# First full version of the perceiver block in raw Bass: folded projections, split-precision cross-attention, causal self-attention and a top-2 expert layer, on per-engine instruction queues with generated waits

A Trainium2 kernel in raw Bass, reviewed for correctness before it was run.

## The reference

~~~python
import numpy as np
import jax
import jax.numpy as jnp
def _softmax(x, axis=-1):
    return jax.nn.softmax(x, axis=axis)
def _gelu(x):
    return jax.nn.gelu(x, approximate=True)
def _silu(x):
    return jax.nn.silu(x)
def _sigmoid(x):
    return jax.nn.sigmoid(x)
def _layernorm(x, axis=-1, eps=1e-05):
    m = jnp.mean(x, axis=axis, keepdims=True)
    v = jnp.var(x, axis=axis, keepdims=True)
    return (x - m) / jnp.sqrt(v + eps)
def _scatter_add(tgt, idx, src, axis=0):
    return tgt.at[idx].add(src)
def _segment_sum(src, seg, n):
    return jax.ops.segment_sum(src, seg, n)
kernel_name = 'mk_perceiver_d1_seqx_r2_31ae89'
def setup_inputs(seed: int=0):
    np.random.seed(seed)
    _w = jnp.asarray
    def _rec_inputs():
        import jax
        import jax.numpy as jnp
        _rk = jax.random.key(seed)
        x = -0.0003929 + 0.9999 * jax.random.normal(jax.random.fold_in(_rk, 1), (16, 128, 512), jnp.float32)
        _lenS = 128 - jax.random.randint(jax.random.fold_in(_rk, 7), (16,), 0, max(1, 128 // 4) + 1, jnp.int32)
        _lenS2 = 2048 - jax.random.randint(jax.random.fold_in(_rk, 8), (16,), 0, max(1, 2048 // 4) + 1, jnp.int32)
        _ctx_1024P = jax.random.normal(jax.random.fold_in(_rk, 11), (16, 16, 512), jnp.float32)
        _ctx_1024c = jax.random.dirichlet(jax.random.fold_in(_rk, 511), 0.3 * jnp.ones((16,), jnp.float32), (16, 2048))
        _ctx_1024t = jnp.einsum('bsk,bkd->bsd', _ctx_1024c, _ctx_1024P)
        _ctx_1024t = _ctx_1024t * jax.lax.rsqrt(jnp.mean(jnp.square(_ctx_1024t)) + 1e-12) * 0.953939
        ctx_1024 = 4.13588e-05 + 0.999923 * (_ctx_1024t + 0.3 * jax.random.normal(jax.random.fold_in(_rk, 611), (16, 2048, 512), jnp.float32))
        return (x, ctx_1024)
    x, ctx_1024 = _rec_inputs()
    def _L0_xattn_setup():
        import jax, jax.numpy as jnp
        import numpy as np
        key = jax.random.key(seed)
        k1, k2 = jax.random.split(key)
        B, L, V, D = (8, 1024, 512, 512)
        hidden_states = jax.random.normal(k1, (B, L, D), dtype=jnp.float32)
        visual_hidden_state = jax.random.normal(k2, (B, V, D), dtype=jnp.float32)
        return {'hidden_states': hidden_states, 'visual_hidden_state': visual_hidden_state}
    _L0_xattn_all = _L0_xattn_setup()
    _L0_xattn_in = {k: v for k, v in _L0_xattn_all.items() if k in ()}
    del _L0_xattn_all
    def _L0_attn_setup():
        import jax, jax.numpy as jnp
        import numpy as np
        import math
        B, T, C = (2, 1024, 512)
        H, L = (16, 64)
        DH = C // H
        DHE = DH // 2
        THETA = 10000.0
        def _rope_cache(t, dim):
            inv_freq = 1.0 / THETA ** (jnp.arange(0, dim, 2, dtype=jnp.float32) / dim)
            freqs = jnp.arange(t, dtype=jnp.float32)[:, None] * inv_freq[None, :]
            emb = jnp.concatenate((freqs, freqs), axis=-1)
            return (jnp.cos(emb), jnp.sin(emb))
        def _apply_rope(x, cos, sin):
            x1 = x[..., 0::2]
            x2 = x[..., 1::2]
            rot = jnp.stack((-x2, x1), axis=-1).reshape(x.shape)
            return x * cos[None, None] + rot * sin[None, None]
        key = jax.random.key(seed)
        ks = jax.random.split(key, 10)
        s = 0.02
        return {'x': jax.random.normal(ks[0], (B, T, C), jnp.float32), 'Wq_down': jax.random.normal(ks[1], (C, H * L), jnp.float32) * s, 'Wk_down': jax.random.normal(ks[2], (C, H * L), jnp.float32) * s, 'Wv_down': jax.random.normal(ks[3], (C, H * L), jnp.float32) * s, 'Wq_up_c': jax.random.normal(ks[4], (L, DHE), jnp.float32) * s, 'Wq_up_e': jax.random.normal(ks[5], (L, DHE), jnp.float32) * s, 'Wk_up_c': jax.random.normal(ks[6], (L, DHE), jnp.float32) * s, 'Wk_up_e': jax.random.normal(ks[7], (L, DHE), jnp.float32) * s, 'Wv_up': jax.random.normal(ks[8], (L, DH), jnp.float32) * s, 'Wc': jax.random.normal(ks[9], (C, C), jnp.float32) * s}
    _L0_attn_all = _L0_attn_setup()
    _L0_attn_in = {k: v for k, v in _L0_attn_all.items() if k in ('Wq_down', 'Wk_down', 'Wv_down', 'Wq_up_c', 'Wq_up_e', 'Wk_up_c', 'Wk_up_e', 'Wv_up', 'Wc')}
    del _L0_attn_all
    def _L0_ffn_setup():
        import jax, jax.numpy as jnp
        import numpy as np
        B, L, H = (8, 1024, 512)
        E, K, R = (8, 2, 64)
        def _gates(cls_tok, Wr):
            logits = cls_tok @ Wr.T
            top_vals, top_idx = jax.lax.top_k(logits, K)
            neg_inf = jnp.full_like(logits, -jnp.inf)
            rows = jnp.arange(logits.shape[0])[:, None]
            masked = neg_inf.at[rows, top_idx].set(top_vals)
            return jax.nn.softmax(masked, axis=-1)
        key = jax.random.key(seed)
        k1, k2, k3, k4 = jax.random.split(key, 4)
        x = jax.random.normal(k1, (B, L, H), dtype=jnp.float32)
        Wr = jax.random.normal(k2, (E, H), dtype=jnp.float32) * (1.0 / np.sqrt(H))
        A = jax.random.normal(k3, (E, R, H), dtype=jnp.float32) * (1.0 / np.sqrt(H))
        Bw = jax.random.normal(k4, (E, H, R), dtype=jnp.float32) * (1.0 / np.sqrt(R))
        return {'x': x, 'Wr': Wr, 'A': A, 'Bw': Bw}
    _L0_ffn_all = _L0_ffn_setup()
    _L0_ffn_in = {k: v for k, v in _L0_ffn_all.items() if k in ('Wr', 'A', 'Bw')}
    del _L0_ffn_all
    return {'x': x, 'ctx_1024': ctx_1024, 'L0_attn_Wq_down': _L0_attn_in['Wq_down'], 'L0_attn_Wk_down': _L0_attn_in['Wk_down'], 'L0_attn_Wv_down': _L0_attn_in['Wv_down'], 'L0_attn_Wq_up_c': _L0_attn_in['Wq_up_c'], 'L0_attn_Wq_up_e': _L0_attn_in['Wq_up_e'], 'L0_attn_Wk_up_c': _L0_attn_in['Wk_up_c'], 'L0_attn_Wk_up_e': _L0_attn_in['Wk_up_e'], 'L0_attn_Wv_up': _L0_attn_in['Wv_up'], 'L0_attn_Wc': _L0_attn_in['Wc'], 'L0_ffn_Wr': _L0_ffn_in['Wr'], 'L0_ffn_A': _L0_ffn_in['A'], 'L0_ffn_Bw': _L0_ffn_in['Bw']}
def reference(x, ctx_1024, L0_attn_Wq_down, L0_attn_Wk_down, L0_attn_Wv_down, L0_attn_Wq_up_c, L0_attn_Wq_up_e, L0_attn_Wk_up_c, L0_attn_Wk_up_e, L0_attn_Wv_up, L0_attn_Wc, L0_ffn_Wr, L0_ffn_A, L0_ffn_Bw):
    import jax
    import jax.numpy as jnp
    def _L0_xattn_ref(hidden_states, visual_hidden_state):
        import jax, jax.numpy as jnp
        import numpy as np
        scores = jnp.einsum('bld,bvd->blv', hidden_states, visual_hidden_state)
        probs = jax.nn.softmax(scores, axis=-1)
        return jnp.einsum('blv,bvd->bld', probs, visual_hidden_state)
    def _L0_attn_ref(x, Wq_down, Wk_down, Wv_down, Wq_up_c, Wq_up_e, Wk_up_c, Wk_up_e, Wv_up, Wc):
        import jax, jax.numpy as jnp
        import numpy as np
        import math
        B, T, C = (2, 1024, 512)
        H, L = (16, 64)
        DH = C // H
        DHE = DH // 2
        THETA = 10000.0
        def _rope_cache(t, dim):
            inv_freq = 1.0 / THETA ** (jnp.arange(0, dim, 2, dtype=jnp.float32) / dim)
            freqs = jnp.arange(t, dtype=jnp.float32)[:, None] * inv_freq[None, :]
            emb = jnp.concatenate((freqs, freqs), axis=-1)
            return (jnp.cos(emb), jnp.sin(emb))
        def _apply_rope(x, cos, sin):
            x1 = x[..., 0::2]
            x2 = x[..., 1::2]
            rot = jnp.stack((-x2, x1), axis=-1).reshape(x.shape)
            return x * cos[None, None] + rot * sin[None, None]
        b, t, c = x.shape
        q_lat = (x @ Wq_down).reshape(b, t, H, L)
        k_lat = (x @ Wk_down).reshape(b, t, H, L)
        v_lat = (x @ Wv_down).reshape(b, t, H, L)
        q_c = jnp.einsum('bthl,ld->bhtd', q_lat, Wq_up_c)
        q_e = jnp.einsum('bthl,ld->bhtd', q_lat, Wq_up_e)
        k_c = jnp.einsum('bthl,ld->bhtd', k_lat, Wk_up_c)
        k_e = jnp.einsum('bthl,ld->bhtd', k_lat, Wk_up_e)
        v = jnp.einsum('bthl,ld->bhtd', v_lat, Wv_up)
        cos, sin = _rope_cache(t, DHE)
        q = jnp.concatenate([q_c, _apply_rope(q_e, cos, sin)], axis=-1)
        k = jnp.concatenate([k_c, _apply_rope(k_e, cos, sin)], axis=-1)
        scale = 1.0 / math.sqrt(DH)
        scores = jnp.einsum('bhqd,bhkd->bhqk', q, k) * scale
        causal = jnp.tril(jnp.ones((t, t), dtype=bool))
        scores = jnp.where(causal[None, None], scores, -jnp.inf)
        att = jax.nn.softmax(scores, axis=-1)
        y = jnp.einsum('bhqk,bhkd->bhqd', att, v)
        y = y.transpose(0, 2, 1, 3).reshape(b, t, c)
        return y @ Wc
    def _L0_ffn_ref(x, Wr, A, Bw):
        import jax, jax.numpy as jnp
        import numpy as np
        B, L, H = (8, 1024, 512)
        E, K, R = (8, 2, 64)
        def _gates(cls_tok, Wr):
            logits = cls_tok @ Wr.T
            top_vals, top_idx = jax.lax.top_k(logits, K)
            neg_inf = jnp.full_like(logits, -jnp.inf)
            rows = jnp.arange(logits.shape[0])[:, None]
            masked = neg_inf.at[rows, top_idx].set(top_vals)
            return jax.nn.softmax(masked, axis=-1)
        gates = _gates(x[:, 0, :], Wr)
        mid = jnp.einsum('blh,erh->belr', x, A)
        expert_out = jnp.einsum('belr,ehr->belh', mid, Bw)
        weighted = jnp.einsum('be,belh->blh', gates, expert_out)
        return x + weighted
    x = x + _L0_xattn_ref(_layernorm(x, axis=-1), ctx_1024)
    x = x + _L0_attn_ref(_layernorm(x, axis=-1), L0_attn_Wq_down, L0_attn_Wk_down, L0_attn_Wv_down, L0_attn_Wq_up_c, L0_attn_Wq_up_e, L0_attn_Wk_up_c, L0_attn_Wk_up_e, L0_attn_Wv_up, L0_attn_Wc)
    x = x + _L0_ffn_ref(_layernorm(x, axis=-1), L0_ffn_Wr, L0_ffn_A, L0_ffn_Bw)
    return x
_drawn_inputs = setup_inputs
def setup_inputs(seed=0):
    import zlib
    import numpy as np
    out = dict(_drawn_inputs(seed))
    spreads = {}
    factors = {'L0_attn_Wq_down': 8.0,
     'L0_attn_Wk_down': 8.0,
     'L0_attn_Wv_down': 8.0,
     'L0_attn_Wq_up_c': 8.0,
     'L0_attn_Wq_up_e': 8.0,
     'L0_attn_Wk_up_c': 8.0,
     'L0_attn_Wk_up_e': 8.0,
     'L0_attn_Wc': 8.0}
    for name, (base, spread) in spreads.items():
        noise = np.random.default_rng([zlib.crc32(name.encode()), seed]).standard_normal(out[name].shape)
        drawn = base * np.exp(spread * noise) if base else spread * noise
        out[name] = jnp.asarray(drawn.astype(out[name].dtype))
    for name, factor in factors.items():
        out[name] = (out[name] * factor).astype(out[name].dtype)
    return out
~~~

## The kernel

A first version; none has passed the check yet.

The kernel runs all sixteen batches on one core. It streams the context in both layouts and splits it into high and low float32r parts, so that three fast matmuls stand in for one float32 product. The down and up projections are folded once at setup, and self-attention uses a block-diagonal key matrix and three bf16 parts for probabilities and values. Every engine has an ordered queue and one semaphore, and each instruction names the events it needs. The tail of batch b-1 is interleaved with the cross-attention of batch b through generators.

~~~python
import numpy as np
import concourse.bass as bass
from concourse import mybir
from contextlib import ExitStack
F32, F32R, BF16, U32 = mybir.dt.float32, mybir.dt.float32r, mybir.dt.bfloat16, mybir.dt.uint32
ALU, ACT, AX = mybir.AluOpType, mybir.ActivationFunctionType, mybir.AxisListType
P = 128
NB, T, D, S = 16, 128, 512, 2048
H, L, DH = 16, 64, 32
DHE = DH // 2
E, R = 8, 64
KD = D // P
NCH = S // 512
HG = H // 4
PIECE = 1024
NPT = 8
RAW, SPLIT = 6, 5
VW = 3 * DH + 1
EPS = 1e-5
MASK = -1e30
class Lane:
    def __init__(self, sem, step=1):
        self.sem, self.step, self.count, self.queue, self.waited = sem, step, 0, [], {}
    def do(self, make, *after, signal=True):
        waits = []
        for lane, value in filter(None, after):
            if self.waited.get(lane, 0) < value:
                self.waited[lane] = value
                waits.append((lane.sem, value))
        self.queue.append((waits, make, signal))
        self.count += signal
        return (self, self.count) if signal else None
    def play(self, eng):
        for waits, make, signal in self.queue:
            for sem, value in waits:
                eng.wait_ge(sem, value)
            made = make(eng)
            if signal:
                made.then_inc(self.sem, 1)
class Loads:
    def __init__(self, sem):
        self.sem, self.count = sem, 0
    def load(self, lane, make, *after):
        self.count += 16
        sem = self.sem
        lane.do(lambda e: make(e).then_inc(sem, 16), *after, signal=False)
        return (self, self.count)
def perceiver(nc, x, ctxT, ctx, wdT, wup_c, wup_e, wup_v, wc, wrT, expA, expB, cos_t, sin_t, mask_t, ident_t,
              slot_t, out):
    with ExitStack() as stack:
        def sb(name, shape, dt=F32):
            return stack.enter_context(nc.sbuf_tensor(name, shape, dt))
        def ps(name, shape, dt=F32):
            return stack.enter_context(nc.psum_tensor(name, shape, dt))
        def sem(name):
            return stack.enter_context(nc.semaphore(name))
        raw = sb("ctx_raw", [P, RAW, PIECE])
        hi = sb("ctx_high", [P, SPLIT, PIECE], F32R)
        lo = sb("ctx_low", [P, SPLIT, PIECE], F32R)
        prob = sb("cross_prob", [P, S])
        pT_hi = sb("cross_probT_high", [P, 2, 512], F32R)
        pT_lo = sb("cross_probT_low", [P, 2, 512], F32R)
        w_hi = sb("wqkv_high", [P, KD, 3 * D], F32R)
        w_lo = sb("wqkv_low", [P, KD, 3 * D], F32R)
        wc_hi = sb("wc_high", [P, KD, D], F32R)
        wc_lo = sb("wc_low", [P, KD, D], F32R)
        x_in = sb("x_in", [P, 2, D])
        x1 = sb("x1", [P, D])
        xn = sb("x_normed", [P, D])
        xn1 = sb("x_normed_first", [P, D])
        q1_hi = sb("cross_qT_high", [P, 2, D], F32R)
        q1_lo = sb("cross_qT_low", [P, 2, D], F32R)
        t_hi = sb("tokensT_high", [P, D], F32R)
        t_lo = sb("tokensT_low", [P, D], F32R)
        qk = sb("qk_roped", [P, 2, D])
        rope_b = sb("rope_scratch", [P, 2 * H, DHE])
        qT = sb("qT", [P, D])
        kbd = sb("kT_block_diagonal", [P, HG, 512])
        vp = sb("v_parts", [P, H, VW], BF16)
        v_res = sb("v_residue", [P, D])
        sc = sb("self_scores", [P, 2, 512])
        p_part = sb("self_probT_parts", [P, 2, 3, 512], BF16)
        p_res = sb("self_probT_residue", [P, 512])
        y = sb("y", [P, D])
        ya = sb("expert_A", [P, KD, 2 * R])
        yb = sb("expert_B", [P, D])
        midT = sb("midT", [P, T])
        wr = sb("wrT", [P, KD, E])
        cosb = sb("rope_cos", [P, DHE])
        sinb = sb("sin_signed", [P, DHE])
        mask = sb("causal_mask", [P, T])
        ident = sb("identity", [P, P])
        slot = sb("second_expert", [P, 2])
        powm = sb("minus_half", [P, 1])
        st = sb("stats", [P, 3, 16])
        cmax = sb("cross_chunk_max", [P, NCH])
        nmax = sb("cross_neg_max", [P, 1])
        rsum = sb("cross_row_sums", [P, NCH])
        rinv = sb("cross_row_inverse", [P, 2])
        smax = sb("self_max", [P, 2, 4])
        sinv = sb("self_sum_inverse", [P, 4])
        top = sb("gate_top", [P, 8])
        topi = sb("gate_index", [P, 8], U32)
        gt = sb("gate_scratch", [P, 8])
        bank_s = [ps(f"bank_scores{i}", [P, 512]) for i in range(2)]
        bank_t = [ps(f"bank_transposed{i}", [P, 512]) for i in range(2)]
        bank_o = ps("bank_cross_out", [P, 512])
        bank_a = ps("banks_self", [P, 3, 512])
        pe, act, dve, pool, sp = (Lane(sem(n)) for n in ("pe", "act", "dve", "pool", "sp"))
        setup_loads = Loads(sem("setup_loads"))
        down_loads = [Loads(sem(f"down_loads{j}")) for j in range(3)]
        piece_loads = [Loads(sem(f"piece_loads{i}")) for i in range(RAW)]
        x_loads = [Loads(sem(f"x_loads{i}")) for i in range(2)]
        expert_loads = Loads(sem("expert_loads"))
        stores = Loads(sem("stores"))
        def f32(ap):
            return ap.bitcast(F32)
        def hi_lo(src, high, low, *after):
            e_hi = act.do(lambda e: e.activation(high, src, ACT.Copy), *after)
            return dve.do(lambda e: e.tensor_tensor(low, src, f32(high), ALU.subtract), e_hi, *after)
        def mm(o, a, b, start, stop, *after, signal=False, **kw):
            return pe.do(lambda e: e.matmul(o, a, b, start=start, stop=stop, **kw), *after, signal=signal)
        def transpose4(bank, tiles, *after):
            for i, tile in enumerate(tiles):
                ev = pe.do(lambda e, i=i, tile=tile: e.transpose(bank[:, i * P:(i + 1) * P], tile, ident[:, :]),
                           *after, signal=i == 3)
            return ev
        class Ring:
            def __init__(self, bufs):
                self.bufs, self.free, self.n = bufs, [None] * len(bufs), -1
            def take(self):
                self.n += 1
                self.i = self.n % len(self.bufs)
                return self.i, self.bufs[self.i], self.free[self.i]
        ring_t = Ring([b[:, :] for b in bank_t])
        ring_s = Ring([b[:, :] for b in bank_s])
        ring_a = Ring([bank_a[:, i, :] for i in range(3)])
        ring_p = Ring([0, 1])
        ring_sc = Ring([0, 1])
        ring_pp = Ring([0, 1])
        def load(dst, src, *after):
            return setup_loads.load(sp, lambda e: e.dma_start(dst, src), *after)
        stage = prob[:, :].rearrange("p (k n) -> p k n", k=KD)
        up = sc[:, 0, 0:192].rearrange("p (j n) -> p j n", j=3)
        z_up = dve.do(lambda e: e.memset(sc[:, :, :], 0.0))
        z_kbd = dve.do(lambda e: e.memset(kbd[:, :, :], 0.0))
        c_pow = dve.do(lambda e: e.memset(powm[:, :], -0.5))
        one_vp = dve.do(lambda e: e.memset(vp[:, :, 3 * DH:VW], 1.0))
        load(ident[:, :], ident_t)
        load(x_in[:, 0, :], x[0])
        load(cosb[:, :], cos_t)
        load(sinb[:, :], sin_t)
        load(mask[:, :], mask_t)
        load(slot[:, :], slot_t)
        load(wr[:, :, :], wrT)
        for g in range(2):
            rows = slice(g * L, (g + 1) * L)
            for j in range(2):
                load(up[rows, j, g * DH:g * DH + DHE], wup_c[j], z_up)
                load(up[rows, j, g * DH + DHE:(g + 1) * DH], wup_e[j])
            load(up[rows, 2, g * DH:(g + 1) * DH], wup_v)
        consts = load(stage, wc.rearrange("(k p) n -> p k n", p=P))
        wc_split = hi_lo(stage, wc_hi[:, :, :], wc_lo[:, :, :], consts)
        pieces = {}
        sent = [0]
        raw_free, split_free = [None] * RAW, [None] * SPLIT
        def send_piece():
            n = sent[0]
            if n >= NB * 2 * NPT:
                return
            sent[0] += 1
            b, i = divmod(n, 2 * NPT)
            src = ctxT[b, i] if i < NPT else ctx[b, i - NPT]
            r = n % RAW
            pieces[n] = piece_loads[r].load(sp, lambda e: e.dma_start(raw[:, r, :], src), raw_free[r])
        def split_piece(n):
            r, s = n % RAW, n % SPLIT
            natural = n % (2 * NPT) >= NPT
            e_hi = act.do(lambda e: e.activation(hi[:, s, :], raw[:, r, :], ACT.Copy), pieces[n], split_free[s])
            lane = pool if natural else dve
            e_lo = lane.do(lambda e: e.tensor_tensor(lo[:, s, :], raw[:, r, :], f32(hi[:, s, :]), ALU.subtract),
                           pieces[n], split_free[s], e_hi)
            raw_free[r] = e_lo
            send_piece()
            split_done[n] = (e_hi, e_lo)
        split_done = {}
        split_next = [0]
        def split_ahead(upto):
            while split_next[0] < min(upto, NB * 2 * NPT):
                split_piece(split_next[0])
                split_next[0] += 1
        def next_piece(use):
            assert use < split_next[0]
            return use % SPLIT, split_done[use]
        stat_free = [None] * 3
        def layernorm(which, src, dst, ready, *dst_free):
            s = st[:, which, :]
            a = dve.do(lambda e: e.bn_stats(s[:, 0:6], src), ready, stat_free[which])
            a = dve.do(lambda e: e.bn_aggr(s[:, 8:10], s[:, 0:6]), a)
            a = dve.do(lambda e: e.tensor_scalar(s[:, 10:11], s[:, 9:10], EPS, None, ALU.add), a)
            a = pool.do(lambda e: e.tensor_tensor(s[:, 11:12], s[:, 10:11], powm[:, :], ALU.pow), a, c_pow)
            a = dve.do(lambda e: e.tensor_scalar(dst, src, s[:, 8:9], s[:, 11:12], ALU.subtract, ALU.mult), a, *dst_free)
            stat_free[which] = a
            return a
        def chunks(t):
            return [t[:, c * P:(c + 1) * P] for c in range(KD)]
        x_ready = {0: consts}
        cross_q = {}
        xn1_free = [None]
        q1_free = [None, None]
        x_free = [None, None]
        def prepare_query(b):
            i = b % 2
            if b:
                x_ready[b] = x_loads[i].load(sp, lambda e: e.dma_start(x_in[:, i, :], x[b]), x_free[i])
            n = layernorm(0, x_in[:, i, :], xn1[:, :], x_ready[b], xn1_free[0])
            k, bank, free = ring_t.take()
            t = transpose4(bank, chunks(xn1), n, free, consts)
            xn1_free[0] = t
            ring_t.free[k] = hi_lo(bank, q1_hi[:, i, :], q1_lo[:, i, :], t, q1_free[i])
            cross_q[b] = ring_t.free[k]
        cross_out = {}
        prob_free, x1_free, o_free = [wc_split], [None], [None]
        def cross_attention(b):
            i, base = b % 2, b * 2 * NPT
            maxes = []
            for c in range(NCH):
                split_ahead(base + 2 * c + 4)
                k, bank, free = ring_s.take()
                for half in range(2):
                    n = base + 2 * c + half
                    s, (e_hi, e_lo) = next_piece(n)
                    for j in range(2):
                        kk = 2 * half + j
                        th, tl = hi[:, s, j * 512:(j + 1) * 512], lo[:, s, j * 512:(j + 1) * 512]
                        qh, ql = (q[:, i, kk * P:(kk + 1) * P] for q in (q1_hi, q1_lo))
                        mm(bank, qh, th, kk == 0, False, cross_q[b], free, e_hi)
                        mm(bank, qh, tl, False, False, e_lo)
                        last = mm(bank, ql, th, False, kk == 3, signal=j == 1)
                    split_free[s] = last
                q1_free[i] = last
                ring_s.free[k] = dve.do(lambda e, bank=bank, c=c: e.tensor_scalar(
                    prob[:, c * 512:(c + 1) * 512], bank, 1.0, None, ALU.mult, ALU.max,
                    accum_out=cmax[:, c:c + 1]), last, prob_free[0])
                maxes.append(ring_s.free[k])
                yield
            m = dve.do(lambda e: e.tensor_reduce(nmax[:, :], cmax[:, :], AX.X, ALU.max, negate=True), maxes[-1],
                       prob_free[0])
            exps = [act.do(lambda e, c=c: e.activation(
                prob[:, c * 512:(c + 1) * 512], prob[:, c * 512:(c + 1) * 512], ACT.Exp, bias=nmax[:, :],
                accum_out=rsum[:, c:c + 1]), m, o_free[0]) for c in range(NCH)]
            split_ahead(base + NPT + 2)
            yield
            r = dve.do(lambda e: e.tensor_reduce(rinv[:, 0:1], rsum[:, :], AX.X, ALU.add), exps[-1], o_free[0])
            r = dve.do(lambda e: e.reciprocal(rinv[:, 1:2], rinv[:, 0:1]), r)
            def transpose_probs(g):
                k, bank, free = ring_t.take()
                t = transpose4(bank, chunks(prob[:, g * 512:(g + 1) * 512]), exps[g], free)
                j, slot_, pfree = ring_p.take()
                ring_t.free[k] = hi_lo(bank, pT_hi[:, j, :], pT_lo[:, j, :], t, pfree)
                return j, ring_t.free[k], t
            ahead = transpose_probs(0)
            for g in range(NCH):
                split_ahead(base + NPT + 2 * g + 4)
                j, ready, t = ahead
                if g + 1 < NCH:
                    ahead = transpose_probs(g + 1)
                yield
                for half in range(2):
                    s, (e_hi, e_lo) = next_piece(base + NPT + 2 * g + half)
                    for u in range(2):
                        tile = 2 * half + u
                        vh, vl = hi[:, s, u * 512:(u + 1) * 512], lo[:, s, u * 512:(u + 1) * 512]
                        ph, pl = (p[:, j, tile * P:(tile + 1) * P] for p in (pT_hi, pT_lo))
                        first, end = g == 0 and tile == 0, g == NCH - 1 and tile == 3
                        mm(bank_o[:, :], ph, vh, first, False, ready, e_hi, o_free[0])
                        mm(bank_o[:, :], ph, vl, False, False, e_lo)
                        last = mm(bank_o[:, :], pl, vh, False, end, signal=u == 1)
                    split_free[s] = last
                ring_p.free[j] = last
            prob_free[0] = t
            o = dve.do(lambda e: e.scalar_tensor_tensor(x1[:, :], bank_o[:, :], rinv[:, 1:2], x_in[:, i, :],
                                                        ALU.mult, ALU.add), last, r, x1_free[0])
            o_free[0] = x_free[i] = cross_out[b] = o
            yield
        qk_free = qT_free = kbd_free = vp_free = t_free = xn_free = y_free = None
        heads = lambda ap: ap.rearrange("p (h d) -> p h d", d=DH)
        def project(banks, w_high, w_low, ready, *after):
            for c in range(KD):
                sh, sl = t_hi[:, c * P:(c + 1) * P], t_lo[:, c * P:(c + 1) * P]
                for st_, w in ((sh, w_high), (sh, w_low), (sl, w_high)):
                    for j, bank in enumerate(banks):
                        ev = mm(bank, st_, w[:, c, j * D:(j + 1) * D], c == 0 and st_ is sh and w is w_high,
                                c == KD - 1 and st_ is sl, ready, *after,
                                signal=c == KD - 1 and st_ is sl)
            return ev
        free = {}
        def self_attention_and_ffn(b):
            n = layernorm(1, x1[:, :], xn[:, :], cross_out[b], free.get("xn"))
            k, bank, bfree = ring_t.take()
            t = transpose4(bank, chunks(xn), n, bfree)
            free["xn"] = t
            tok = ring_t.free[k] = hi_lo(bank, t_hi[:, :], t_lo[:, :], t, free.get("t"))
            yield
            takes = [ring_a.take() for _ in range(3)]
            banks = [bk for _, bk, _ in takes]
            order = [i for i, _, _ in takes]
            done = project(banks, w_hi, w_lo, tok, folded, *[f for _, _, f in takes])
            free["t"] = done
            qb, kb, vb = banks
            for j, bk in ((0, qb), (1, kb)):
                src, dst = heads(bk), heads(qk[:, j, :])
                e_c = act.do(lambda e, src=src, dst=dst: e.activation(dst[:, :, 0:DHE], src[:, :, 0:DHE], ACT.Copy),
                             done, free.get("qk"))
                half = rope_b[:, j * H:(j + 1) * H, :]
                pair = lambda ap: ap.rearrange("p h (i two) -> p h i two", two=2)
                cos_b = cosb[:, :].unsqueeze(1).to_broadcast([P, H, DHE])
                sn = sinb[:, :].rearrange("p (i two) -> p i two", two=2)
                swaps = []
                for a in range(2):
                    swaps.append(dve.do(lambda e, a=a, src=src, half=half, sn=sn: e.tensor_tensor(
                        pair(half)[:, :, :, a], pair(src[:, :, DHE:DH])[:, :, :, 1 - a],
                        sn[:, :, a].unsqueeze(1).to_broadcast([P, H, DHE // 2]), ALU.mult),
                        e_c, free.get("rope")))
                e_m = dve.do(lambda e, src=src, dst=dst, cos_b=cos_b: e.tensor_tensor(
                    dst[:, :, DHE:DH], src[:, :, DHE:DH], cos_b, ALU.mult), e_c, free.get("qk"))
                ring_a.free[order[j]] = e_m
                e_r = dve.do(lambda e, dst=dst, half=half: e.tensor_tensor(
                    dst[:, :, DHE:DH], dst[:, :, DHE:DH], half, ALU.add), e_m, *swaps)
            free["rope"] = roped = e_r
            part = lambda i: vp[:, :, i * DH:(i + 1) * DH]
            a = act.do(lambda e: e.activation(part(2), heads(vb), ACT.Copy), done, free.get("vp"))
            a2 = ring_a.free[order[2]] = dve.do(lambda e: e.tensor_tensor(heads(v_res[:, :]), heads(vb), part(2),
                                                                        ALU.subtract), a, free.get("v_res"))
            a = act.do(lambda e: e.activation(part(1), heads(v_res[:, :]), ACT.Copy), a2, free.get("vp"))
            v_ready = pool.do(lambda e: e.tensor_tensor(part(0), heads(v_res[:, :]), part(1), ALU.subtract),
                              a, a2, free.get("vp"))
            free["v_res"] = v_ready
            yield
            k, bank, bfree = ring_t.take()
            t = transpose4(bank, chunks(qk[:, 0, :]), roped, e_c, bfree)
            q_ready = ring_t.free[k] = act.do(lambda e, bank=bank: e.activation(qT[:, :], bank, ACT.Copy), t,
                                              free.get("qT"))
            k, bank, bfree = ring_t.take()
            t = transpose4(bank, chunks(qk[:, 1, :]), bfree)
            free["qk"] = t
            for h in range(4):
                rows = slice(h * DH, (h + 1) * DH)
                k_ready = act.do(lambda e, h=h, rows=rows, bank=bank: e.activation(
                    kbd[rows, :, h * T:(h + 1) * T], bank[rows, :].rearrange("p (g t) -> p g t", g=HG), ACT.Copy),
                    t, free.get("kbd"), z_kbd)
            ring_t.free[k] = k_ready
            yield
            scale = DH ** -0.5
            def scores(g):
                i, bank, bfree = ring_a.take()
                e = mm(bank, qT[:, g * P:(g + 1) * P], kbd[:, g, :], True, True, q_ready, k_ready, bfree, signal=True)
                free["qT"] = free["kbd"] = e
                j, _, sfree = ring_sc.take()
                s3 = sc[:, j, :].rearrange("p (h t) -> p h t", h=4)
                a = ring_a.free[i] = dve.do(lambda en, s3=s3, bank=bank: en.tensor_tensor(
                    s3, bank.rearrange("p (h t) -> p h t", h=4),
                    mask[:, :].unsqueeze(1).to_broadcast([P, 4, T]), ALU.add), e, sfree)
                a = dve.do(lambda en, s3=s3, j=j: en.tensor_reduce(smax[:, j, :], s3, AX.X, ALU.max), a, sfree)
                a = pool.do(lambda en, s3=s3, j=j: en.tensor_tensor(
                    s3, s3, smax[:, j, :].unsqueeze(2).to_broadcast([P, 4, T]), ALU.subtract), a)
                a = act.do(lambda en, j=j: en.activation(sc[:, j, :], sc[:, j, :], ACT.Exp, scale=scale), a)
                return j, a
            def probs_transposed(j, ready):
                k, bank, bfree = ring_t.take()
                t = transpose4(bank, chunks(sc[:, j, :]), ready, bfree)
                ring_sc.free[j] = t
                m, _, pfree = ring_pp.take()
                hi_, mid_, lo_ = (p_part[:, m, i, :] for i in range(3))
                a = act.do(lambda e: e.activation(hi_, bank, ACT.Copy), t, pfree)
                b_ = ring_t.free[k] = dve.do(lambda e: e.tensor_tensor(p_res[:, :], bank, hi_, ALU.subtract), a,
                                             free.get("p_res"))
                c_ = act.do(lambda e: e.activation(mid_, p_res[:, :], ACT.Copy), b_)
                d_ = pool.do(lambda e: e.tensor_tensor(lo_, p_res[:, :], mid_, ALU.subtract), c_, b_)
                free["p_res"] = d_
                return m, d_
            def values(g, m, ready):
                i, bank, bfree = ring_a.take()
                for h in range(4):
                    for part_ in range(3):
                        o = bank[:, h * VW + part_ * DH:(h + 1) * VW]
                        e = mm(o, p_part[:, m, part_, h * T:(h + 1) * T], vp[:, 4 * g + h, part_ * DH:VW],
                               part_ == 0, part_ == 2, ready, v_ready, one_vp, bfree,
                               signal=h == 3 and part_ == 2)
                ring_pp.free[m] = e
                free["vp"] = e
                o4 = bank[:, 0:4 * VW].rearrange("p (h n) -> p h n", n=VW)
                y3 = heads(y[:, g * P:(g + 1) * P])
                r1 = dve.do(lambda en: en.reciprocal(sinv[:, :].unsqueeze(2), o4[:, :, 3 * DH:VW]), e, free.get("sinv"))
                r2 = ring_a.free[i] = dve.do(lambda en: en.tensor_reduce(
                    y3, o4[:, :, 0:3 * DH].rearrange("p h (i d) -> p h d i", i=3), AX.X, ALU.add), e, free.get("y"))
                r3 = dve.do(lambda en: en.tensor_tensor(y3, y3, sinv[:, :].unsqueeze(2).to_broadcast([P, 4, DH]),
                                                        ALU.mult), r1, r2)
                free["sinv"] = r3
                return r3
            sg = [scores(0), scores(1)]
            yield
            pg = probs_transposed(*sg[0])
            yield
            for g in range(HG):
                nxt = probs_transposed(*sg[g + 1]) if g + 1 < HG else None
                if g + 2 < HG:
                    sg.append(scores(g + 2))
                y_ready = values(g, *pg)
                pg = nxt
                yield
            k, bank, bfree = ring_t.take()
            t = transpose4(bank, chunks(y), y_ready, bfree)
            free["y"] = t
            tok = ring_t.free[k] = hi_lo(bank, t_hi[:, :], t_lo[:, :], t, free.get("t"))
            yield
            i, bank, bfree = ring_a.take()
            done = project([bank], wc_hi, wc_lo, tok, wc_split, bfree)
            free["t"] = done
            x2 = ring_a.free[i] = dve.do(lambda e, bank=bank: e.tensor_tensor(x1[:, :], bank, x1[:, :], ALU.add), done)
            n = layernorm(2, x1[:, :], xn[:, :], x2, free.get("xn"))
            xr = dve.do(lambda e: e.tensor_tensor(x1[:, :], x1[:, :], xn[:, :], ALU.add), n)
            yield
            k, bank, bfree = ring_t.take()
            t = transpose4(bank, chunks(xn), n, bfree)
            free["xn"] = t
            tT = ring_t.free[k] = act.do(lambda e, bank=bank: e.activation(qT[:, :], bank, ACT.Copy), t,
                                         free.get("qT"))
            yield
            i, bank, bfree = ring_a.take()
            for c in range(KD):
                e = mm(bank[:, 0:E], qT[:, c * P:c * P + 1].to_broadcast([P, P]), wr[:, c, :], c == 0, c == KD - 1,
                       tT, bfree, signal=c == KD - 1)
            a = dve.do(lambda en, bank=bank: en.max(top[:, :], bank[:, 0:E]), e, free.get("gate"))
            a = ring_a.free[i] = dve.do(lambda en, bank=bank: en.max_index(topi[:, :], top[:, :], bank[:, 0:E]), a,
                                        free.get("gate"))
            picked = a
            a = dve.do(lambda en: en.tensor_tensor(gt[:, 0:1], top[:, 1:2], top[:, 0:1], ALU.subtract), a,
                       free.get("gate"))
            a = act.do(lambda en: en.activation(gt[:, 1:2], gt[:, 0:1], ACT.Exp), a)
            a1 = dve.do(lambda en: en.tensor_scalar(gt[:, 2:3], gt[:, 1:2], 1.0, None, ALU.add), a)
            a1 = dve.do(lambda en: en.reciprocal(gt[:, 3:4], gt[:, 2:3]), a1)
            a2_ = dve.do(lambda en: en.tensor_scalar(gt[:, 4:5], gt[:, 1:2], slot[:, 0:1], slot[:, 1:2],
                                                     ALU.mult, ALU.add), a)
            gate = dve.do(lambda en: en.tensor_tensor(gt[:, 5:6], gt[:, 4:5], gt[:, 3:4], ALU.mult), a1, a2_)
            held = {}
            for k_ in range(2):
                def pick(en, k_=k_, held=held):
                    which = en.value_load(topi[0:1, k_:k_ + 1], min_val=0, max_val=E - 1)
                    held[k_] = which
                    return en.dma_start(ya[:, :, k_ * R:(k_ + 1) * R],
                                        expA[bass.ds(which, 1), :, :].rearrange("o p (c r) -> (o p) c r", r=R))
                def pick_b(en, k_=k_, held=held):
                    return en.dma_start(yb[k_ * R:(k_ + 1) * R, :],
                                        expB[bass.ds(held[k_], 1), :, :].rearrange("o p n -> (o p) n"))
                expert_loads.load(pool, pick, picked, free.get("experts"))
                experts = expert_loads.load(pool, pick_b, picked)
            yield
            yield
            i, bank, bfree = ring_a.take()
            for c in range(KD):
                e = mm(bank[:, 0:T], ya[:, c, :], qT[:, c * P:(c + 1) * P], c == 0, c == KD - 1, experts, bfree,
                       signal=c == KD - 1)
            free["qT"] = e
            m = ring_a.free[i] = dve.do(lambda en, bank=bank: en.tensor_scalar(midT[:, :], bank[:, 0:T], gt[:, 5:6],
                                                                              None, ALU.mult), e, gate,
                                        free.get("mid"))
            free["gate"] = m
            yield
            i, bank, bfree = ring_a.take()
            e = mm(bank, midT[:, :], yb[:, :], True, True, m, bfree, signal=True)
            free["experts"] = free["mid"] = e
            o = ring_a.free[i] = dve.do(lambda en, bank=bank: en.tensor_tensor(y[:, :], bank, x1[:, :], ALU.add), e,
                                        xr, free.get("y"))
            x1_free[0] = o
            free["y"] = stores.load(sp, lambda en: en.dma_start(out[b], y[:, :]), o)
            yield
        stage_free = None
        for j in range(3):
            ld = down_loads[j].load(sp, lambda e, j=j: e.dma_start(
                raw[:, 0:4, :].rearrange("p a n -> p (a n)").rearrange("p (g n) -> p g n", g=8),
                wdT[j].rearrange("(g p) n -> p g n", p=P)), stage_free)
            for c in range(KD):
                k, bank, bfree = ring_a.take()
                for g in range(8):
                    e = mm(bank[:, g * 64:(g + 1) * 64],
                           raw[:, g // 2, (g % 2) * 512 + c * P:(g % 2) * 512 + (c + 1) * P], up[:, j, :],
                           True, True, ld, consts, bfree, signal=g == 7)
                ring_a.free[k] = folded = hi_lo(bank, w_hi[:, c, j * D:(j + 1) * D], w_lo[:, c, j * D:(j + 1) * D], e)
            stage_free = e
        for r in range(RAW):
            raw_free[r] = e if r < 4 else None
        ring_sc.free = [e, e]
        for _ in range(RAW):
            send_piece()
        prepare_query(0)
        def step(gen):
            if gen is not None:
                next(gen, None)
        for b in range(NB + 1):
            main = cross_attention(b) if b < NB else None
            tail = self_attention_and_ffn(b - 1) if b else None
            steps = 0
            alive = True
            while alive:
                alive = False
                if tail is not None and next(tail, "end") != "end":
                    alive = True
                if tail is not None and steps >= 4 and next(tail, "end") != "end":
                    alive = True
                if main is not None and next(main, "end") != "end":
                    alive = True
                if steps == 4 and b + 1 < NB:
                    prepare_query(b + 1)
                steps += 1
        with nc.Block() as block:
            @block.sync
            def _(eng):
                sp.play(eng)
                eng.wait_ge(stores.sem, stores.count)
            @block.tensor
            def _(eng):
                pe.play(eng)
            @block.scalar
            def _(eng):
                act.play(eng)
            @block.vector
            def _(eng):
                dve.play(eng)
            @block.gpsimd
            def _(eng):
                pool.play(eng)
def kernel(x, ctx_1024, L0_attn_Wq_down, L0_attn_Wk_down, L0_attn_Wv_down, L0_attn_Wq_up_c, L0_attn_Wq_up_e,
           L0_attn_Wk_up_c, L0_attn_Wk_up_e, L0_attn_Wv_up, L0_attn_Wc, L0_ffn_Wr, L0_ffn_A, L0_ffn_Bw):
    import concourse.bacc as bacc
    from concourse.bass_utils import run_bass_kernel_spmd
    a = np.asarray
    ctx = a(ctx_1024)
    ctxT = ctx.reshape(NB, NCH, 512, 2, 2, P).transpose(0, 1, 3, 5, 4, 2).reshape(NB, NPT, P, PIECE)
    ctxN = ctx.reshape(NB, NPT, 2, P, D).transpose(0, 1, 3, 2, 4).reshape(NB, NPT, P, PIECE)
    inv_freq = (1.0 / np.float32(10000.0) ** (np.arange(0, DHE, 2, dtype=np.float32) / np.float32(DHE))).astype(np.float32)
    angle = np.arange(T, dtype=np.float32)[:, None] * inv_freq[None, :]
    angle = np.concatenate((angle, angle), axis=-1)
    sign = np.where(np.arange(DHE) % 2 == 0, -1.0, 1.0).astype(np.float32)
    arrays = {
        "x": a(x), "ctxT": ctxT, "ctxN": ctxN,
        "wdT": np.stack([a(w).T for w in (L0_attn_Wq_down, L0_attn_Wk_down, L0_attn_Wv_down)]),
        "wup_c": np.stack([a(L0_attn_Wq_up_c), a(L0_attn_Wk_up_c)]),
        "wup_e": np.stack([a(L0_attn_Wq_up_e), a(L0_attn_Wk_up_e)]),
        "wup_v": a(L0_attn_Wv_up), "wc": a(L0_attn_Wc),
        "routerT": a(L0_ffn_Wr).T.reshape(KD, P, E).transpose(1, 0, 2),
        "expA": a(L0_ffn_A).transpose(0, 2, 1).reshape(E, KD, P, R).transpose(0, 2, 1, 3).reshape(E, P, KD * R),
        "expB": a(L0_ffn_Bw).transpose(0, 2, 1),
        "cos_t": np.cos(angle), "sin_t": np.sin(angle) * sign,
        "mask_t": np.where(np.tril(np.ones((T, T), bool)), 0.0, MASK).astype(np.float32),
        "ident_t": np.eye(P, dtype=np.float32),
        "slot_t": np.stack([np.arange(P) >= R, np.arange(P) < R], axis=1).astype(np.float32),
    }
    nc = bacc.Bacc("TRN2", target_bir_lowering=False, num_devices=1)
    arrays = {k: np.ascontiguousarray(v) for k, v in arrays.items()}
    args = [nc.dram_tensor(k, v.shape, mybir.dt.from_np(v.dtype), kind="ExternalInput").ap() for k, v in arrays.items()]
    out = nc.dram_tensor("out", (NB, T, D), F32, kind="ExternalOutput").ap()
    perceiver(nc, *args, out)
    return run_bass_kernel_spmd(nc, [arrays], core_ids=[0]).results[0]["out"]
~~~

## The check

The check is the build for the chip, then a run in the instruction-level simulator with its race detector on. The run must end, and the outputs must be finite and agree with the reference within bounds. The ways it can end:

A. it passes
B. a data race: two accesses to the same memory (SBUF, PSUM or DRAM) that nothing orders, a PSUM bank conflict among them
C. a semaphore race: a wait that different increments can meet, or an increment or clear that is not ordered with a wait and can change what the wait sees
D. deadlock or hang: instructions wait on each other for ever, whether the build finds the cycle, the simulator stops, or the run times out
E. NaN or inf turns up in an output or on the way
F. wrong values: finite, but they differ from the reference by more than the check allows
G. a read of memory that was never written or still holds another tile's data, or an access out of bounds
H. the build refuses the kernel: no space, an operand or instruction that the hardware rules do not allow, or a check of the builder such as low-precision accumulation
I. the chip stops the program with an error

## The review, before the run

**Deadlock.** Every event passed to `do` was emitted earlier, and each queue plays in emission order. The earliest unfinished instruction can therefore always run. `pieces[n]` exists when needed because six loads are sent first and each split sends one more.

**Split ring (5 slots).** Chunk c splits up to piece base+2c+3, which reuses the slot of base+2c-2. That piece was consumed in chunk c-1, so `split_free[s]` is current. At g=3, piece base+17 reuses base+12, consumed at g=2. The next batch's base+19 reuses base+14. All are emitted in time.

**x1 across batches.** This is the tightest ordering. The cross output `o` is emitted on main's call 10, at step 9. The tail runs one call per step through step 3 and two from step 4, so it has made 16 calls by step 9, ahead of main. Call 16 sets `x1_free[0] = o`, so the overwrite sees the right event.

**Rings.** Every `take()` sets its `free` before the next yield, so no second taker sees a stale event.

**PSUM.** Two score, two transpose, one output and three self banks fill all eight. In `hi_lo`, DVE waits for `e_hi`, so ACT and DVE never read one bank together. `e_m` frees the q and k banks after ACT's `e_c`. Pool never touches PSUM.

**Same-engine hazards.** Reductions, rope adds, layernorm steps and gate steps name their own lane's events. `xn`, `cmax` and `smax` are reused only behind later waits.

**DMA semaphores.** `consts` waits for the full setup total. Raw, x, expert and store reloads are issued only after the earlier count has been observed. `topi` is rewritten only after `free["gate"]`, which follows the expert loads and so follows `value_load`.

**Setup aliases.** `stage` in `prob` is released by `wc_split`. `up` in `sc` is released by the last fold matmul through `ring_sc.free = [e, e]`. Raw slots 0-3 wait for the same event.

**Layouts.** `ctxT` piece 2c+half holds feature chunk 2·half+j, matching `kk`. Natural piece 2g+half holds token tile 2·half+u, matching `tile`. Folding maps head 2g+g' to columns of 32. The rope sign is negative on even entries. The expert rows match `slot`. The final residual adds the normalised input, as the reference does.

**Uninitialised reads.** `kbd`, `up` and the ones column of `vp` are memset. All three value parts are written before `v_ready`, and both expert halves are covered by `experts`.

**Values accumulation.** Head groups run one after another in a bank. Parts write 97, 65 and 33 columns, nested to the right, and only the first has `start`. The Trainium skill's PSUM page says a start clears bits, not data, over the bank. Finished heads therefore survive, and later parts add only where bits are set. The narrower `stop` does not matter by that page.

**Numerics.** The dropped low×low term is second order against logits of spread about 22. The mask of -1e30 stays finite and its exponential is zero. Three bf16 parts carry about 24 bits.

**SBUF size.** The tensors sum to about 212,136 bytes per partition. The Trainium skill's SBUF page leaves about 208 KiB, or 212,992 bytes. Padding each small tensor to 32 bytes gives about 212,300, which still fits by under 1 KiB.

**Least trust.** The build side deserves least trust: that SBUF margin, `ALU.pow` in a Pool `tensor_tensor`, `tensor_scalar` with `None` and `ALU.max` feeding `accum_out`, and the zero-step `to_broadcast([P, P])` weights. No rule in hand refuses any of them.

Chances: A 0.63, B 0.06, C 0.02, D 0.03, E 0.02, F 0.08, G 0.03, H 0.12, I 0.01.

Forecast: A

## The result

The version passed the check.

## Why

The passing run is the only one shown, with no earlier try and no run with a part left out. It shows that the build, the race detector and the bounds accepted this code. The reasons below come from reading the code, and each broken variant is not run.

**x1 across two batches.** Cross-attention of batch b writes `x1` while the tail of batch b-1 still needs it. Main emits that write on its tenth call, at step 9. Before that call the tail has had 4 calls in steps 0-3 and 12 in steps 4-9, so 16. The tail's sixteenth call emits the last read and runs `x1_free[0] = o`. The margin is zero. One more `yield` in the tail before that read would leave a stale event in `x1_free[0]` and put the overwrite ahead of the last residual read in the DVE queue, giving a wrong residual.

**Rings.** `ring_t`, which both generators and `prepare_query` share, gets its new free event before any yield. `ring_s` and `ring_a` do too. `ring_p`, `ring_sc` and `ring_pp` hold a slot across yields and are safe through order inside one generator. In the group loop `probs_transposed(*sg[g + 1])` precedes `scores(g + 2)`. When `scores(2)` takes slot 0 of `sc`, the transposes of `scores(0)` have already set its free event. `transpose_probs(g + 2)` likewise follows the matmuls of g, which set `ring_p.free[j] = last`. Calling `transpose_probs(g + 2)` before the matmuls of g would read a stale free event.

**Context slots.** With SPLIT = 5, `split_ahead(base + 2 * c + 4)` reaches piece base+2c+3, which reuses the slot of base+2c-2, consumed in chunk c-1. Splitting two pieces further would overwrite a slot whose reader had not been emitted. `raw_free[r] = e_lo` also covers the ACT read, because `e_lo` waits for `e_hi`.

**DMA counts.** `setup_loads` carries many loads but is waited on only at its total, through `consts`. Each raw slot and each `x_in` slot has its own semaphore, and a reload waits for a reader that has already seen the earlier load.

**Late-built instructions.** `do` stores a function that runs only in `play`. Loop values therefore have to be bound at emission, as in `lambda e, bank=bank, c=c:`. Without `bank=bank`, all four score copies of a batch would read the last bank taken.

**Value groups.** Four heads share one bank, each with its own `start`. The Trainium skill's PSUM page says such a start clears the written-bits of the bank and leaves the data. Each head finishes its three matmuls before the next starts, and the 65- and 33-column parts lie inside the 97 columns of the first. Interleaving heads would make a later part overwrite instead of add.

**PSUM and SBUF.** Banks count 2 + 2 + 1 + 3 = 8. In `hi_lo` the DVE read waits for `e_hi`, so ACT and DVE do not meet in a bank. SBUF tensors sum to 212,136 bytes per partition, against the roughly 208 KiB the Trainium skill's SBUF page calls usable. A seventh raw slot would add 4,096 bytes and exceed that figure.

**Numerics.** The three float32r products leave out low times low, and the low parts are themselves stored as float32r. Three bf16 parts carry the self-attention probabilities and values, and six of their nine part products are computed. The ones column sums the same parts that weight the values. How close the error comes to the allowance is not settled, since neither figure is printed.

## On a chip

The Trainium skill's ScalarE page on activation LUTs gives a measured error of up to 165 ULP for `exp` on inputs in [1,2), and both softmaxes and the gate use `ACT.Exp`. Nothing shown says how the simulator computes it or how wide the check's bounds are, so accuracy on a chip stays open.

## The review in hindsight

The forecast was right. One step that the pass needed was the count for `x1`: main's tenth call at step 9 against the tail's sixteen calls, which puts the last read ahead of the overwrite.

One sentence was wrong as stated: "Every `take()` sets its `free` before the next yield, so no second taker sees a stale event." It holds for `ring_t`, `ring_s` and `ring_a`. It does not hold for `ring_p`, `ring_sc` and `ring_pp`, whose slots are taken in one call and freed after a yield. Those are safe because one generator owns each and frees a slot before taking it again, which had to be shown separately.

The review also did not check that the stored lambdas bind their loop variables, although every instruction is built only in `play`. It listed the build-side doubts and gave H 0.12. The build accepted them all.

## What to carry to other kernels

When generators interleave two batches on one queue per engine, count the calls on each side up to every buffer they share, and note the margin; here it was zero for `x1`. For each ring, check whether a slot is held across a yield, and if so show that its free event is set before the slot's next taker. Where instructions are built later from stored functions, check that every loop value is bound when the function is made.
